# A change to a kernel

A Trainium2 kernel in raw Bass. Each change is traced through the code before it is run; then its result is given, and at the end why.

## The inputs

From the reference program:

~~~python
kernel_name = 'mk_sandwich_d1_jaxref_r4_ad9cb4'
~~~

The reference program's inputs, by name, type and shape:

~~~text
L0_attn_x: float32 [8, 1024, 256]
L0_attn_W_DQ: float32 [256, 64]
L0_attn_W_UQ: float32 [64, 256]
L0_attn_W_QR: float32 [64, 128]
L0_attn_W_DKV: float32 [256, 64]
L0_attn_W_UK: float32 [64, 256]
L0_attn_W_UV: float32 [64, 256]
L0_attn_W_KR: float32 [256, 8]
L0_attn_W_O: float32 [256, 256]
L0_ffn_integration_weight: float32 [256]
L0_ffn_mu: float32 [256]
L0_ffn_router_w1: float32 [256, 64]
L0_ffn_router_b1: float32 [64]
L0_ffn_router_w2: float32 [64, 8]
L0_ffn_router_b2: float32 [8]
L0_ffn_halt_w1: float32 [256, 64]
L0_ffn_halt_b1: float32 [64]
L0_ffn_halt_w2: float32 [64, 1]
L0_ffn_halt_b2: float32 [1]
L0_ffn_expert_w1: float32 [8, 512, 64]
L0_ffn_expert_b1: float32 [8, 64]
L0_ffn_expert_w2: float32 [8, 64, 768]
L0_ffn_expert_b2: float32 [8, 768]
L0_ffn_shared_w1: float32 [512, 64]
L0_ffn_shared_b1: float32 [64]
L0_ffn_shared_w2: float32 [64, 768]
L0_ffn_shared_b2: float32 [768]
L0_ffn_shared_weight: float32 []
L0_ffn_refine_w1: float32 [256, 512]
L0_ffn_refine_b1: float32 [512]
L0_ffn_refine_w2: float32 [512, 256]
L0_ffn_refine_b2: float32 [256]
~~~

## The kernel

This version passes the check below. Parts that the changes do not touch are left out, as marked.

~~~python
from contextlib import ExitStack
import numpy as np
import concourse.bass as bass
from concourse import mybir
F32 = mybir.dt.float32
F32R = mybir.dt.float32r
F16 = mybir.dt.float16
BF16 = mybir.dt.bfloat16
F8 = mybir.dt.float8e4
I8 = mybir.dt.int8
ALU = mybir.AluOpType
ACT = mybir.ActivationFunctionType
P = 128
BATCH, SEQ, D = 8, 1024, 256
TOKENS = BATCH * SEQ
TILES = SEQ // P
HEADS, HEAD, ROPE_DIM = 16, 16, 8
# ... lines 18 to 24 left out
BLOCK = 512
BT = BLOCK // P
EXPERTS, HIDDEN = 8, 64
# ... lines 28 to 31 left out
FULL = 3
EDGE, SHARED = 3, 4
def place(nc, start, tensors):
# ... lines 35 to 39 left out
class Late:
    WIDTH = 14592
    def __init__(self, nc, ctx):
        def sb(name, shape, dt=F32):
            return ctx.enter_context(nc.sbuf_tensor(name, shape, dt))
        self.start = -(-nc.sbuf_base // 32) * 32
        sb("late", [P, self.WIDTH + 8])
        shapes = (("w1", (2, 4, 5 * P)), ("w2", (2, FULL, G3)), ("w2y", (2, G3)), ("w2z", (2, G3)), ("ws2", (2, G3)), ("wr1", (2, 2, HIDDEN)))
        parts, end = place(nc, self.start, [(name, shape, F32R) for name, shape in shapes])
        self.w1, self.w2, self.w2y, self.w2z, self.ws2, self.wr1 = parts
        parts, _ = place(nc, self.start, [("raw_" + name, shape, F32) for name, shape in shapes])
# ... lines 51 to 56 left out
        self.br1 = sb("br1", [HIDDEN, 1])
        self.wr2 = sb("wr2", [HIDDEN, EXPERTS])
        self.br2 = sb("br2", [P, EXPERTS])
# ... lines 60 to 66 stand in the diff
        (self.raw_f1, self.raw_f2), _ = place(nc, self.start, [("raw_" + name, shape, F32) for name, shape in shapes])
        (self.bf2, self.iw), end = place(nc, end, [("bf2", (D,), F32), ("iw", (D,), F32)])
        assert end <= self.start + 4 * 2 * 4 * 5 * P
        self.bf1 = sb("bf1", [P, MC])
        self.shift = sb("shift_r", [P, TOKENS // BLOCK, BT])
# ... lines 72 to 76 left out
        self.row_scale = sb("row_scale", [P, 2, TOKENS // BLOCK, BT])
        self.rows = -(-nc.sbuf_base // 32) * 32
        self.xs = nc.alloc_sbuf_tensor_at("xs", [P, 4, BT, D], F32, offset=self.rows)
        self.x_first = self.xs[:, 0]
        self.y_last = nc.alloc_sbuf_tensor_at("y_last", [P, 4, D], F32, offset=self.rows + 4 * BT * D)
# ... lines 82 to 85 left out
    def refine_loads(self, W):
        out = [(self.raw_f1[:, 1], W["refine_w1"].rearrange("(k p) n -> p k n", p=P)),
               (self.raw_f2[:, 1], W["refine_w2"].rearrange("(m p) n -> p m n", p=P)),
# ... lines 89 to 95 stand in the diff
            out.append((dst[:, 0:384].rearrange("p (e h) -> p e h", e=6), W["expert_w1"][1:7, rows, :].rearrange("e p h -> p e h")))
            out.append((dst[:, 384:448], W["expert_w1"][0, rows, :]))
            out.append((dst[:, 448:512], W["expert_w1"][7, rows, :]))
            out.append((dst[:, 512:576], W["shared_w1"][rows]))
            if c < 2:
                out.append((dst[:, 576:640], W["halt_w1"][rows]))
        for m in range(FULL):
            out.append((self.raw_w2[:, 1, m], W["expert_w2"][2 * m + 1:2 * m + 3].rearrange("f h n -> (f h) n")))
            out.append((self.b1[:, m:m + 1], W["expert_b1"][2 * m + 1:2 * m + 3].rearrange("f h -> (f h)").unsqueeze(1)))
        for i, e in ((0, 0), (1, 7)):
            out.append((self.b1[64 * i:64 * i + 64, EDGE:EDGE + 1], W["expert_b1"][e].unsqueeze(1)))
            for r in (0, 64):
                out.append((self.raw_w2y[r:r + 64, i], W["expert_w2"][e]))
# ... lines 109 to 115 stand in the diff
            (self.raw_ws2[0:64, 0], W["shared_w2"]),
            (self.raw_ws2[64:128, 0], W["shared_w2"]),
            (self.raw_ws2[0:64, 1], W["shared_w2"]),
            (self.raw_ws2[64:65, 1], W["shared_b2"].unsqueeze(0)),
            (self.raw_ws2[96:97, 1], W["shared_b2"].unsqueeze(0)),
            (self.halt_w2[64:128], W["halt_w2"]),
            (self.halt_b2[:], W["halt_b2"].partition_broadcast(P)),
            (self.raw_wr1[:, 1], W["router_w1"].rearrange("(k p) h -> p k h", p=P)),
            (self.br1[:], W["router_b1"].unsqueeze(1)),
            (self.wr2[:], W["router_w2"]),
            (self.br2[:], W["router_b2"].partition_broadcast(P)),
            (self.mu[:], W["mu"].partition_broadcast(P)),
            (self.mu_col[:, 0:1], W["mu"][0:P].unsqueeze(1)),
            (self.mu_col[:, 1:2], W["mu"][P:2 * P].unsqueeze(1)),
            (self.share[:, 0:1], W["shared_weight"].partition_broadcast(P)),
            (self.lower_no[:], consts["lower_no"].partition_broadcast(P)),
        ]
        return out
def attention(nc, late, x_dram, consts_dram, w_dram, late_dram, x1_dram):
# ... lines 135 to 141 left out
    BLOCKS = 3
# ... lines 143 to 159 left out
    job_at = {}
    for b in range(BATCH):
        for t, (kind, half, i) in PROJECTION.items():
            job_at[(b - 1) * STEPS + t] = (kind, b, half, i)
        for t, (kind, half, i) in OUTPUT.items():
# ... lines 165 to 172 left out
    ON_ACT = ("XT", "LAT", "KH", "QH", "V", "OT", "OR")
    ON_DVE = ("XT", "LAT", "KR", "QR", "KH", "QH", "OT", "MU")
    act_value = {job: n + 1 for n, job in enumerate([job for job in jobs if job[0] in ON_ACT])}
    dve_value = {job: n + 1 for n, job in enumerate([job for job in jobs if job[0] in ON_DVE])}
    TICKS = range(-2 * STEPS, ALL_STEPS + STEPS)
    with ExitStack() as ctx:
        def sb(name, shape, dt=F32):
            return ctx.enter_context(nc.sbuf_tensor(name, shape, dt))
        def sem(name):
            return ctx.enter_context(nc.semaphore(name))
        psum = ctx.enter_context(nc.psum_tensor("psum_a", [P, 8, 512], F32))
        ACC_BANK, WORK_BANK = 4, 6
        ident = late.ident
        assert nc.sbuf_base <= late.rows
        v = nc.alloc_sbuf_tensor_at("v", [P, 2, TILES, heads, dh + 1], F32, offset=late.rows)
        sb("v_space", [P, late.rows - nc.sbuf_base + 4 * 2 * TILES * heads * (dh + 1)], I8)
        y = sb("y", [P, 4, D])
        early, end = place(nc, late.start, (
            ("x_in", (TILES, D), F32), ("xn_t", (2, 2, 512), F32R), ("latent_t", (2, 512), F32R), ("rope_a", (512,), F32),
            ("rope_b", (512,), F32), ("kq_parts", (2, 2, 2, 512), F16), ("q_rope_parts", (2, 512), F16), ("cos", (SEQ,), F32),
            ("sin", (SEQ,), F32), ("w_latent", (2, 2, 128), F32R), ("w_kr", (2, 2, 40), F32R), ("w_qr", (2, 2, heads * dr), F32R),
# ... lines 194 to 200 stand in the diff
        k_rope_a = sb("k_rope_a", [dr, 512])
        k_rope_b = sb("k_rope_b", [dr, 512])
        k_rope_parts = sb("k_rope_parts", [dr, 2, 512], F16)
        k_stack = sb("k_stack", [BLOCKS * (dh + dr), heads, SEQ], F16)
        q_stack = sb("q_stack", [BLOCKS * (dh + dr), heads, SEQ], F16)
# ... lines 206 to 264 left out
        late_cleared = sem("late_cleared")
        late_in = sem("late_in")
# ... lines 267 to 273 stand in the diff
        @block.sync
        def _(sp):
            sp.dma_start(x_in[:], x_v[0]).then_inc(x_loaded, 16)
            sp.dma_start(ident[:], consts_dram["ident"]).then_inc(ident_in, 16)
            for dst, src in ((raw_latent[:, :, 0:64], w_dram["W_DQ"].rearrange("(k p) n -> p k n", p=P)),
# ... lines 279 to 285 left out
                             (cos[:], consts_dram["cos"]), (sin[:], consts_dram["sin"])):
# ... lines 287 to 302 left out
            def load_stacks(b, g):
# ... lines 304 to 311 left out
                for i, part in enumerate(K_ORDER):
                    row = i * (dh + dr) + dh
                    sp.dma_start(k_stack[row:row + dr, hs, :],
                                 k_rope_dram[b % 2, part].unsqueeze(1).to_broadcast([dr, 4, SEQ])).then_inc(stacked[g], 16)
# ... lines 316 to 326 left out
            for w in range(-1, BATCH + 1):
# ... lines 328 to 340 left out
                if after + 1 < BATCH:
                    sp.wait_ge(job_done, number[("XT", after, 1, 1)] + 1)
# ... lines 343 to 351 left out
        def _(pool):
# ... lines 353 to 379 left out
            def add_residual(b, half):
# ... lines 381 to 383 left out
                rows = y_of(b, half)
                pool.tensor_tensor(rows[:], rows[:], x_res[:], ALU.add).then_inc(sum_ready, 1)
# ... lines 386 to 419 left out
        def _(act):
            def read_out(job):
                kind, b, half, i = job
                src = psum[:, WORK_BANK + number[job] % 2, :]
                act.wait_ge(job_done, number[job] + 1)
                if kind == "XT":
                    if (b, half) != (0, 0):
                        pb, ph = (b, 0) if half else (b - 1, 1)
                        act.wait_ge(job_done, number[("LAT", pb, ph, 0)] + 1)
                    dst = xn_t[:, 0, i]
                if kind == "LAT":
                    if (b, half) != (0, 0):
                        pb, ph = (b, 0) if half else (b - 1, 1)
                        act.wait_ge(job_done, number[("V", pb, ph, 1)] + 1)
                    act.activation(latent_t[0:64, 0], src[0:64], ACT.Copy)
                    dst, src = latent_t[64:128, 1], src[64:128]
                if kind in ("KH", "QH"):
                    if (b, half) != (0, 0):
                        act.wait_ge(scratch_written, 16 * SCRATCH_DMAS * (2 * b + half))
                    dst = kq_parts[:, 0 if kind == "KH" else 1, 0, i, :]
                if kind == "V":
                    if b >= 2:
                        act.wait_ge(pv_done, STEPS * (b - 1))
                    if b < 2:
                        act.wait_ge(cleared, 2)
                    t = 4 * half + 2 * i
                    dst = v[:, b % 2, t:t + 2, :, 0:dh]
                    src = src.rearrange("p (t h d) -> p t h d", t=2, d=dh)
                if kind == "OT":
                    if (b, half) != (0, 0):
                        pb, ph = (b, 0) if half else (b - 1, 1)
                        act.wait_ge(job_done, number[("OR", pb, ph, 1)] + 1)
                    dst = attn_t[:, 0, i]
                if kind == "OR":
                    if (b, half) == (BATCH - 1, 1):
                        act.wait_ge(pv_done, STEPS * b)
                    elif (b, half) != (0, 0):
                        act.wait_ge(x1_stored, 16 * (2 * b + half))
                    dst = y_of(b, half)[:, 2 * i:2 * i + 2, :]
                    src = src.rearrange("p (t n) -> p t n", t=2)
                act.activation(dst, src, ACT.Copy).then_inc(act_evac, 1)
# ... lines 461 to 468 left out
            def copy_acc(gci):
# ... lines 470 to 472 left out
                act.activation(acc_sb[:, gci % 2, :], psum[:, ACC_BANK + gci % 2, :], ACT.Copy).then_inc(acc_copied, 1)
# ... lines 474 to 484 left out
        def _(dve):
# ... lines 486 to 544 left out
            def read_out(job):
                kind, b, half, i = job
                src = psum[:, WORK_BANK + number[job] % 2, :]
                cols = slice(512 * half, 512 * half + 512)
                if kind == "MU":
                    dve.wait_ge(late_in, 16 * len(late_loads))
                    dve.wait_ge(job_done, number[job] + 1)
                    dve.tensor_tensor(late.b1[:], late.b1[:], src[:, 0:5], ALU.add)
                    dve.tensor_tensor(late.br1[:], late.br1[:], src[0:HIDDEN, 5:6], ALU.add).then_inc(dve_evac, 1)
                    return
                if kind == "KR":
                    dve.wait_ge(job_done, number[job] + 1)
                    if (b, half) != (0, 0):
                        dve.wait_ge(k_rope_read, 2 * b + half)
                    dve.tensor_tensor(k_rope_a[:], src[0:dr], cos[0:dr, cols], ALU.mult)
                    dve.tensor_tensor(k_rope_b[:], src[32:32 + dr], sin[32:32 + dr, cols], ALU.mult).then_inc(dve_evac, 1)
                    return
                if kind == "QR":
                    dve.wait_ge(job_done, number[job] + 1)
                    if i == 0 and (b, half) != (0, 0):
                        dve.wait_ge(q_rope_read, 2 * b + half)
                    dst, table = ((rope_a, cos), (rope_b, sin))[i]
                    dve.tensor_tensor(dst[:], src, table[:, cols], ALU.mult).then_inc(dve_evac, 1)
                    return
                if kind == "XT":
                    hi, lo = xn_t[:, 0, i].bitcast(F32), xn_t[:, 1, i]
                if kind == "LAT":
                    dve.wait_ge(act_evac, act_value[job])
                    dve.tensor_tensor(latent_t[64:128, 0], src[0:64], latent_t[0:64, 0].bitcast(F32), ALU.subtract)
                    dve.tensor_tensor(latent_t[0:64, 1], src[64:128], latent_t[64:128, 1].bitcast(F32), ALU.subtract).then_inc(dve_evac, 1)
                    return
                if kind in ("KH", "QH"):
                    f = 0 if kind == "KH" else 1
                    hi, lo = kq_parts[:, f, 0, i, :], kq_parts[:, f, 1, i, :]
                if kind == "OT":
                    hi, lo = attn_t[:, 0, i].bitcast(F32), attn_t[:, 1, i]
                dve.wait_ge(act_evac, act_value[job])
                dve.tensor_tensor(lo, src, hi, ALU.subtract).then_inc(dve_evac, 1)
# ... lines 583 to 605 left out
            def y_normalize(b, half):
                dve.wait_ge(y_rstd_ready, 2 * b + half + 1)
                for t in range(4):
                    rows = y_of(b, half)[:, t, :]
                    last = dve.tensor_scalar(rows, rows, y_mean[:, t:t + 1], y_rstd[:, t:t + 1], ALU.subtract, ALU.mult)
                last.then_inc(y_ready, 1)
            def split_late(step):
                w1, w2, w2y, w2z, ws2, wr1 = late.w1, late.w2, late.w2y, late.w2z, late.ws2, late.wr1
                raw_w1, raw_w2, raw_z, raw_s2, raw_r1 = late.raw_w1, late.raw_w2, late.raw_w2z, late.raw_ws2, late.raw_wr1
                bias_rows = ((0, slice(96, 96 + EXPERTS)), (1, slice(32, 32 + EXPERTS)))
# ... lines 616 to 623 stand in the diff
                if step == 1:
                    last = dve.tensor_copy(w1[:, 0], raw_w1[:, 1])
                if step == 2:
                    last = dve.tensor_copy(w2[:, 0], raw_w2[:, 1])
                if step == 3:
                    dve.tensor_copy(wr1[:, 0], raw_r1[:, 1])
                    dve.tensor_copy(ws2[:, 0], raw_s2[:, 0])
                    for i, rows in bias_rows:
                        last = dve.tensor_copy(late_up[rows], raw_z[rows, i])
                if step == 4:
                    for i, rows in bias_rows:
                        dve.tensor_tensor(raw_z[rows, i], raw_z[rows, i], late_up[rows].bitcast(F32), ALU.subtract)
                    for i, rows in ((0, slice(0, 64)), (1, slice(64, 128))):
                        last = dve.tensor_tensor(raw_z[rows, i], raw_z[rows, i], w2y[rows, i].bitcast(F32), ALU.subtract)
# ... lines 638 to 660 left out
            def first_normalize():
# ... lines 662 to 665 left out
                                             ALU.subtract, ALU.mult)
                then_wait(last)
# ... lines 668 to 673 stand in the diff
                    first_stats()
                if tick == X_FIRST_TICK + 3:
                    first_normalize()
                if SPLIT_TICK <= tick < SPLIT_TICK + late.SPLITS:
                    split_late(tick - SPLIT_TICK)
# ... lines 679 to 686 stand in the diff
                            y_row_stats(w - 1, half, t - first)
                        if t == first + 2:
                            y_moments(w - 1, half)
                        if t == first + 4:
# ... lines 691 to 699 left out
        def _(pe):
# ... lines 701 to 708 left out
            def bank_free(job):
                if number[job] >= 2:
                    before = jobs[number[job] - 2]
                    if before[0] in ON_DVE:
                        pe.wait_ge(dve_evac, dve_value[before])
                    else:
                        pe.wait_ge(act_evac, act_value[before])
            def run(job):
                kind, b, half, i = job
                bank = psum[:, WORK_BANK + number[job] % 2, :]
# ... lines 719 to 723 left out
                if kind in ("KR", "LAT"):
                    w = w_kr if kind == "KR" else w_latent
                    out = bank[0:40] if kind == "KR" else bank
                    for k in range(2):
                        pe.wait_ge(dve_evac, dve_value[("XT", b, half, k)])
# ... lines 729 to 739 left out
                if kind == "V":
                    for n in range(2):
                        rows = slice(128 * (2 * i + n), 128 * (2 * i + n) + 128)
# ... lines 743 to 749 left out
                if kind == "OR":
                    for n in range(2):
                        rows = slice(128 * (2 * i + n), 128 * (2 * i + n) + 128)
# ... lines 753 to 758 left out
            def mean_column(m):
                job = ("MU", BATCH - 1, 0, 0)
                bank = psum[:, WORK_BANK + number[job] % 2, :]
                if m == 0:
                    pe.wait_ge(late_in, 16 * len(late_loads))
# ... lines 764 to 814 left out
def mixture(nc, late, x1_dram, w_dram, xf_dram):
    blk_v = x1_dram.rearrange("(i t p) d -> i p t d", p=P, t=BT)
    xf_v = xf_dram.rearrange("(i t p) d -> i p t d", p=P, t=BT)
    BLOCKS = TOKENS // BLOCK
    SLOTS = 3
    XS, MASKS = 4, 3
    mean, rstd = late.row_scale[:, 0], late.row_scale[:, 1]
    groups = [(0, 0)] + [g for k in range(BLOCKS - 1) for g in ((k + 1, 0), (k, 1))] + [(BLOCKS - 1, 1)]
# ... lines 823 to 826 left out
    def beside(gi):
        if gi == 0:
            return "first", 1
        if gi % 2 == 1:
            return ("second", gi // 2) if gi + 1 < len(groups) else ("none", 0)
        return ("first", gi // 2 + 1) if gi // 2 + 1 < BLOCKS else ("second", BLOCKS - 1)
    def hid_set(k, it):
        return 1 - it if (k, it) in ((0, 0), (BLOCKS - 1, 1)) else it
    def first_x(k):
# ... lines 836 to 843 stand in the diff
            return [first_x(k)] + first_layer(k)
        if kind == "second":
            x_t = [("XT", k, 1, c) for c in range(4)]
            early = 2 if 0 < k < BLOCKS - 1 else 0
            return [x_t[:early], x_t[early:], [("H", k, 1, SHARED), ("H", k, 1, EDGE), ("H", k, 1, 0)],
                    [("HT", k, 1, 0), ("H", k, 1, 1), ("H", k, 1, 2)]]
# ... lines 850 to 853 left out
        for t in range(BT):
            order += [("slot", BT * gi + t, s) for s in range(SLOTS)] + behind[t]
# ... lines 856 to 864 stand in the diff
    GELS = 3
    gel_turn = {job: n for n, job in enumerate(hidden)}
    lower_value, made = {}, 0
    for job in hidden:
        made += 2 if job[3] == EDGE else 1
        lower_value[job] = made
    shared = [job for job in jobs if job[0] == "H" and job[3] == SHARED]
    shared_turn = {job: n for n, job in enumerate(shared)}
    with ExitStack() as ctx:
        def sb(name, shape, dt=F32):
            return ctx.enter_context(nc.sbuf_tensor(name, shape, dt))
        def sem(name):
            return ctx.enter_context(nc.semaphore(name))
        psum = ctx.enter_context(nc.psum_tensor("psum_f", [P, 8, 512], F32))
        B_BANK, AG_BANK = 3, 5
        soft_psum = psum[:, B_BANK:B_BANK + 2, :].rearrange("p a n -> p (a n)")
# ... lines 881 to 887 stand in the diff
        soft_b = sb("soft_b", [P, 2, SLOTS, D])
        hid = nc.alloc_sbuf_tensor_at("hid", [P, 2, 2, 5, BLOCK], F32R, offset=nc.sbuf_base)
        late.xf = nc.alloc_sbuf_tensor_at("xf", [P, 4, BT, D], F32, offset=nc.sbuf_base + 4 * 2 * 5 * BLOCK)
        late.xf_start = nc.sbuf_base + 4 * 2 * 5 * BLOCK
        sb("hid_space", [P, 4 * 2 * 2 * 5 * BLOCK], I8)
        half_neg = sb("half_neg_f", [P, BT])
# ... lines 894 to 900 stand in the diff
        picked = sb("picked", [P, 2, 2, 2, 4, P], F32R)
        gates = sb("gates", [P, 2, SLOTS, 2 * D])
        terms = sb("terms", [P, SLOTS, 2, D])
        router_h = sb("router_h", [HIDDEN, BLOCK])
# ... lines 905 to 912 left out
        lg_in = sb("lg_in", [P, BT, EXPERTS])
        lg = sb("lg", [P, BT, EXPERTS])
        above = sb("above", [P, BT, EXPERTS, EXPERTS])
        level = sb("level", [P, BT, EXPERTS, EXPERTS])
        rank = sb("rank", [P, BT, EXPERTS])
        chosen = sb("chosen", [P, BT, EXPERTS])
        earlier = sb("earlier", [P, BT, EXPERTS])
        cleared = sem("f_cleared")
        split_step = sem("f_split_step")
# ... lines 922 to 927 stand in the diff
        rstd_ready = sem("f_rstd_ready")
        xn_ready = sem("f_xn_ready")
        job_done = sem("f_job_done")
        act_read = sem("f_act_read")
        dve_read = sem("f_dve_read")
# ... lines 933 to 944 left out
        def bank(job):
            return psum[:, number[job] % 3, :]
        def job_ready(eng, job):
            eng.wait_ge(job_done, number[job] + 1)
        def act_took(eng, job):
            eng.wait_ge(act_read, act_value[job])
        def dve_took(eng, job):
            eng.wait_ge(dve_read, dve_value[job])
        def bank_read(eng, job):
            (dve_took if on_dve(job) else act_took)(eng, job)
# ... lines 955 to 958 left out
        def _(sp):
            for k in (2, 3, 1):
# ... lines 961 to 967 stand in the diff
                        sp.dma_start(dst, src).then_inc(late.f_in, 16)
                    n = first_unit[k - 1, 1] + BT - 1
# ... lines 970 to 975 left out
                if k + XS < BLOCKS:
                    sp.wait_ge(xf_stored[k % XS], 16 * (k // XS + 1))
                    sp.dma_start(xs[:, k % XS], blk_v[k + XS]).then_inc(x_loaded[k % XS], 16)
# ... lines 979 to 984 stand in the diff
                pool.wait_ge(stats_ready, k)
                pool.tensor_tensor(rstd[:, k], veps[:], half_neg[:], ALU.pow).then_inc(rstd_ready, 1)
            def lower_parts(job):
                _, k, it, m = job
                act_took(pool, job)
# ... lines 990 to 998 left out
            for m in (EDGE, *range(FULL)):
                lower_parts(("H", 0, 0, m))
            x_scale(1)
            for n in range(UNITS):
                gi, t = divmod(n, BT)
                kind, k = beside(gi)
                hidden_jobs = [job for job in fills(gi)[1 + t] if job in gel_turn] if t < BT - 1 else []
                if t == 3 and kind == "first" and k + 1 < BLOCKS:
# ... lines 1007 to 1010 left out
        def _(act):
# ... lines 1012 to 1014 left out
            def read_out(job):
                kind, k, it, i = job
                src = bank(job)
                job_ready(act, job)
                if kind == "XT":
                    act.activation(ctx_t[:, 0, i], src, ACT.Copy, scale=-1.0 if i < 2 else 1.0).then_inc(act_read, 1)
                if kind == "RT":
                    act.activation(router_h[:], src[0:HIDDEN], ACT.Gelu, bias=br1[:]).then_inc(act_read, 1)
                if kind == "LG":
                    if k > 0:
                        act.wait_ge(onehot_ready, k)
# ... lines 1026 to 1034 stand in the diff
                        act.wait_ge(shared_lower_made, turn)
                    b = b1[:, SHARED:SHARED + 1]
                    act.activation(gel[:, GELS], src, ACT.Gelu, bias=b)
                    act.activation(shid[0:64, hid_set(k, it), 1], src[0:64], ACT.Gelu, bias=b[0:64])
                    act.activation(shid[0:64, hid_set(k, it), 0], src[0:64], ACT.Gelu, bias=b[0:64]).then_inc(act_read, 1)
                if kind == "H" and i != SHARED:
                    turn = gel_turn[job]
                    if turn >= GELS:
                        act.wait_ge(lower_made, lower_value[hidden[turn - GELS]])
                    b = b1[:, i:i + 1]
                    up, low = hid[:, hid_set(k, it), 0], hid[:, hid_set(k, it), 1]
                    act.activation(gel[:, turn % GELS], src, ACT.Gelu, bias=b)
                    if i == EDGE:
                        act.activation(up[0:64, 0], src[0:64], ACT.Gelu, bias=b[0:64])
                        act.activation(low[64:128, 4], src[0:64], ACT.Gelu, bias=b[0:64])
                        act.activation(low[0:64, 0], src[64:128], ACT.Gelu, bias=b[64:128])
                        act.activation(up[64:128, 4], src[64:128], ACT.Gelu, bias=b[64:128]).then_inc(act_read, 1)
                    else:
                        act.activation(up[:, 1 + i], src, ACT.Gelu, bias=b).then_inc(act_read, 1)
            def gate(n, s):
                it = unit_of(n)[1]
                first = D if it == 0 else 0
# ... lines 1057 to 1061 left out
            def softplus(n, slots):
                act.wait_ge(slot_done, SLOTS * n + slots.stop)
                if n == 0:
                    act.wait_ge(late.x1_stored, 16 * BLOCKS)
# ... lines 1066 to 1086 left out
        def _(dve):
# ... lines 1088 to 1093 left out
            def first_values():
                dve.memset(onehot[:], 0.0)
                after(dve.memset(terms[:], 0.0))
                zeros = terms[:].rearrange("p s a n -> p (s a n)")[:, 0:BLOCK]
# ... lines 1098 to 1134 left out
            def x_lower(k, it, c):
                job = ("XT", k, it, c)
                act_took(dve, job)
                dve.scalar_tensor_tensor(out=ctx_t[:, 1, c], in0=bank(job), scalar=-1.0 if c < 2 else 1.0,
                                         in1=ctx_t[:, 0, c].bitcast(F32), op0=ALU.mult, op1=ALU.subtract).then_inc(dve_read, 1)
# ... lines 1140 to 1143 left out
            def route(k):
                act_took(dve, ("LG", k, 0, 0))
                other = lg[:].unsqueeze(2).to_broadcast([P, BT, EXPERTS, EXPERTS])
                own = lg[:].unsqueeze(3).to_broadcast([P, BT, EXPERTS, EXPERTS])
                before = lower_no[:].unsqueeze(1).to_broadcast([P, BT, EXPERTS, EXPERTS])
                first, second = onehot[:, :, 0:EXPERTS], onehot[:, :, 64:64 + EXPERTS]
                then_wait(dve.tensor_tensor(lg[:], lg_in[:], br2[:].unsqueeze(1).to_broadcast([P, BT, EXPERTS]), ALU.add))
                dve.tensor_tensor(above[:], other, own, ALU.is_gt)
                then_wait(dve.tensor_tensor(level[:], other, own, ALU.is_ge))
# ... lines 1153 to 1156 left out
                then_wait(dve.tensor_tensor(level[:], chosen[:].unsqueeze(2).to_broadcast([P, BT, EXPERTS, EXPERTS]), before, ALU.mult))
                then_wait(dve.tensor_reduce(earlier[:], level[:], mybir.AxisListType.X, ALU.add))
                if k > 0:
                    job_ready(dve, ("MT", k - 1, 0, 0))
                dve.scalar_tensor_tensor(out=first, in0=earlier[:], scalar=0.0, in1=chosen[:], op0=ALU.is_equal, op1=ALU.mult)
# ... lines 1162 to 1164 left out
                then_wait(dve.tensor_tensor(rank[:], first, second, ALU.subtract))
# ... lines 1166 to 1171 left out
            def coefficients(k, it):
                act_took(dve, ("HT", k, it, 0))
                h, c = haltv[:, hid_set(k, it)], coef[:, hid_set(k, it)]
                then_wait(dve.tensor_scalar(h[:, 1], h[:, 0], 0.5, 0.5, ALU.mult, ALU.add))
                then_wait(dve.tensor_tensor(c[:, 0], alpha[:, k % 2], h[:, 1].unsqueeze(2).to_broadcast([P, BT, SLOTS]), ALU.mult))
                then_wait(dve.tensor_scalar(c[:, 1], c[:, 0], -0.5 * HALF_STEP, None, ALU.mult))
# ... lines 1178 to 1198 stand in the diff
                    for part, done in ((0, upper_picked), (1, lower_picked)):
                        if (t, s, part) == (0, 0, 1):
                            dve.wait_ge(lower_made, lower_value[("H", k, it, FULL - 1)])
                        first = part if s == 0 else 1 - part
                        dve.tensor_tensor(picked[:, n % 2, s, part], hid[:, hid_set(k, it), part, first:first + 4, tile_of(t)].bitcast(F32),
                                          masks[:, k % MASKS, s, first:first + 4, tile_of(t)], ALU.mult).then_inc(done, 1)
            def integrate(n):
# ... lines 1206 to 1212 left out
                def wide(a):
                    return a.unsqueeze(1).to_broadcast([P, SLOTS, D])
# ... lines 1215 to 1218 left out
                if it == 0:
                    then_wait(dve.tensor_tensor(q, sp_b, c.unsqueeze(2).to_broadcast([P, SLOTS, D]), ALU.mult))
# ... lines 1221 to 1258 left out
            first_values()
            x_row_stats(1)
# ... lines 1261 to 1267 stand in the diff
            for c in range(2):
                x_lower(1, 0, c)
            pick(0)
            pick(1)
            for n in range(UNITS):
# ... lines 1273 to 1280 stand in the diff
                    pick(n + 2)
                if t == 0 and kind == "second":
                    for c in range(2 if 0 < k < BLOCKS - 1 else 0, 4):
                        x_lower(k, 1, c)
                if t == 1 and kind == "first":
                    mask_columns(k)
                if next_kind == "first":
                    for c in range(2):
                        x_lower(next_k, 0, c)
                if next_kind == "second" and 0 < next_k < BLOCKS - 1:
# ... lines 1291 to 1296 left out
                if kind == "first":
# ... lines 1298 to 1313 left out
        def _(pe):
            pe.wait_ge(late.split, late.SPLITS)
            def bank_free(job):
                if number[job] >= 3:
                    bank_read(pe, jobs[number[job] - 3])
# ... lines 1319 to 1330 left out
            def run(job):
# ... lines 1332 to 1336 left out
                if kind == "XT":
# ... lines 1338 to 1341 left out
                    bank_free(job)
                    src = xs[:, k % XS] if i < 2 else vs[:, k % 2]
                    for t in range(BT):
                        if it == 1:
                            pe.wait_ge(unit_done, first_unit[k, 0] + t + 1)
                        last = pe.transpose(bank(job)[:, tile_of(t)], src[:, t, P * (i % 2):P * (i % 2) + P], ident[:])
                if kind == "LG":
                    act_took(pe, ("RT", k, 0, 0))
                    bank_free(job)
                    for t in range(BT):
                        last = pe.matmul(bank(job)[:, EXPERTS * t:EXPERTS * t + EXPERTS], router_h[:, tile_of(t)], wr2[:],
                                         start=True, stop=True)
                if kind == "HT":
                    act_took(pe, ("H", k, it, SHARED))
                    bank_free(job)
                    for t in range(BT):
                        last = pe.matmul(bank(job)[:, t:t + 1], gel[64:128, GELS, tile_of(t)], halt_w2[64:128], start=True, stop=True)
                if kind == "MT":
                    pe.wait_ge(onehot_ready, k + 1)
# ... lines 1361 to 1372 stand in the diff
                tok = tile_of(t)
                soft_out = soft_psum[:, D * s:D * s + D]
# ... lines 1375 to 1386 left out
                if s == 0:
                    if n == 0:
                        pe.wait_ge(weights_ready, 1)
                    if t == 0:
                        pe.wait_ge(shared_lower_made, shared_turn[("H", k, it, SHARED)] + 1)
# ... lines 1392 to 1421 left out
def refine(nc, late, x1_dram, xf_dram, out_dram):
# ... lines 1423 to 1425 left out
    BLOCKS = TOKENS // BLOCK
    mean, rstd = late.row_scale[:, 0], late.row_scale[:, 1]
    BUFS, AHEAD = 6, 4
# ... lines 1429 to 1439 left out
    with ExitStack() as ctx:
        def sb(name, shape, dt=F32):
            return ctx.enter_context(nc.sbuf_tensor(name, shape, dt))
        def sem(name):
            return ctx.enter_context(nc.semaphore(name))
        psum = ctx.enter_context(nc.psum_tensor("psum_r", [P, 8, 512], F32))
# ... lines 1446 to 1468 left out
        act_read = sem("r_act_read")
        dve_read = sem("r_dve_read")
# ... lines 1471 to 1479 left out
        def bank(job):
            return psum[:, number[job] % 8, :]
        def job_ready(eng, job):
            eng.wait_ge(job_done, number[job] + 1)
        block = ctx.enter_context(nc.Block())
        @block.sync
        def _(sp):
# ... lines 1487 to 1509 left out
            for q in range(BUFS):
                sp.wait_ge(stored[q], 16 * len(range(q, BLOCKS, BUFS)))
        @block.gpsimd
        def _(pool):
            pool.memset(half_neg[:], -0.5).then_inc(cleared, 1)
            pool.wait_ge(cleared, 1)
            for k in range(BLOCKS + 3):
                if k < BLOCKS:
                    for m in range(MC)[:2]:
                        pool.wait_ge(act_read, act_value[("H", k, m)])
# ... lines 1520 to 1524 left out
                if k < BLOCKS:
                    for m in range(MC)[2:]:
                        pool.wait_ge(act_read, act_value[("H", k, m)])
# ... lines 1528 to 1533 left out
        def _(act):
# ... lines 1535 to 1551 left out
            for k in range(-1, BLOCKS + 2):
                if k + 1 < BLOCKS:
                    for c in range(2):
                        job_ready(act, ("XT", k + 1, c))
                        act.activation(ctx_t[:, (k + 1) % 2, 0, c], bank(("XT", k + 1, c)), ACT.Copy, scale=-1.0).then_inc(act_read, 1)
                if 0 <= k < BLOCKS:
                    base(k)
                    for m in range(MC):
# ... lines 1560 to 1563 left out
                        act.activation(hid[:, k % 2, 0, m], bank(("H", k, m)), ACT.Gelu, bias=bf1[:, m:m + 1]).then_inc(act_read, 1)
# ... lines 1565 to 1567 left out
        def _(dve):
# ... lines 1569 to 1574 left out
            def x_lower(k):
                for c in range(2):
                    dve.wait_ge(act_read, act_value[("XT", k, c)])
                    dve.scalar_tensor_tensor(out=ctx_t[:, k % 2, 1, c], in0=bank(("XT", k, c)), scalar=-1.0,
                                             in1=ctx_t[:, k % 2, 0, c].bitcast(F32), op0=ALU.mult, op1=ALU.subtract).then_inc(dve_read, 1)
# ... lines 1580 to 1583 left out
            def add_refined(k):
                dve.wait_ge(biased, k + 1)
                for i in range(2):
                    job = ("RF", k, i)
                    job_ready(dve, job)
                    rows = y[:, k % BUFS, 2 * i:2 * i + 2, :]
                    dve.tensor_tensor(rows, bank(job).rearrange("p (t n) -> p t n", n=D), rows, ALU.add).then_inc(dve_read, 1)
                dve.wait_ge(dve_read, dve_value[("RF", k, 1)])
# ... lines 1592 to 1616 left out
        def _(pe):
            pe.wait_ge(late.f_split, 4)
            for job in order:
                kind, k, i = job
                out = bank(job)
                if number[job] >= 8:
                    before = order[number[job] - 8]
                    if before[0] == "H":
                        pe.wait_ge(act_read, act_value[before])
                    else:
                        pe.wait_ge(dve_read, dve_value[before])
# ... lines 1628 to 1631 left out
                if kind == "H":
                    cols = slice(P * i, P * i + P)
                    for c in range(2):
                        pe.wait_ge(dve_read, dve_value[("XT", k, c)])
# ... lines 1636 to 1639 left out
                if kind == "RF":
                    pe.wait_ge(lower_made, MC * (k + 1))
                    for n in range(2):
                        t = 2 * i + n
                        rows = slice(P * t, P * t + P)
                        for m in range(MC):
                            up, low = hid[:, k % 2, 0, m, rows], hid[:, k % 2, 1, m, rows]
# ... lines 1647 to 1650 left out
def rope_tables():
    inv = np.float32(10000.0) ** (-np.arange(0, ROPE_DIM, 2, dtype=np.float32) / np.float32(ROPE_DIM))
    ang = np.arange(SEQ, dtype=np.float32)[None, :] * inv[:, None]
    cos = np.repeat(np.cos(ang), 2, axis=0)
    sin = np.repeat(np.sin(ang), 2, axis=0)
    sin[0::2] = -sin[0::2]
    up = np.float32(QK_UP)
    return np.tile(cos, (HEADS, 1)).astype(np.float32) * up, np.tile(sin, (HEADS, 1)).astype(np.float32) * up
def kernel(**inputs):
# ... lines 1660 to 1662 left out
    arrays = {}
    def given(name, a):
# ... lines 1665 to 1680 stand in the diff
        a = np.asarray(a)
        a = a.reshape(a.shape or (1,))
        if name.startswith("L0_ffn_"):
            ffn_w[name[len("L0_ffn_"):]] = given(name, a)
        elif name != "L0_attn_x":
            attn_w[name[len("L0_attn_"):]] = given(name, a)
    x1 = nc.dram_tensor("x1_scratch", (TOKENS, D), F32, kind="Internal").ap()
    xf = nc.dram_tensor("xf_scratch", (TOKENS, D), F32, kind="Internal").ap()
    out = nc.dram_tensor("out", (TOKENS, D), F32, kind="ExternalOutput").ap()
    with ExitStack() as ctx:
        late = Late(nc, ctx)
        attention(nc, late, x, consts, attn_w, ffn_w, x1)
# ... lines 1693 to 1696 left out
~~~

## The check

Each version is built for the chip and then run in the instruction-level simulator with its race detector on. The run must end, and the outputs must be finite and agree with the reference within bounds. A version can fail by a data race, a semaphore race, a deadlock, NaN or inf, wrong values, a read of memory that it has not written, or a refusal by the build. The simulator fills memory that was never written with NaN and refuses most reads of bytes that still belong to an earlier tile.

## Change 1, to the kernel above

~~~diff
--- before.py
+++ after.py
@@ -60,7 +60,6 @@
         self.mu = sb("mu_all", [P, D])
         self.mu_col = sb("mu_col", [P, 2])
         self.share = sb("share", [P, 4])
-        self.spread_w = sb("spread_w", [P, 5, P], BF16)
         self.lower_no = sb("lower_no", [P, EXPERTS, EXPERTS])
         shapes = (("wf1", (2, 2, 2 * D)), ("wf2", (2, MC, D)))
         (self.wf1, self.wf2), end = place(nc, self.start, [(name, shape, F32R) for name, shape in shapes])
@@ -89,7 +88,7 @@
                (self.bf2[:], W["refine_b2"].partition_broadcast(P)),
                (self.iw[:], W["integration_weight"].partition_broadcast(P))]
         return out + [(self.bf1[:, m:m + 1], W["refine_b1"][P * m:P * m + P].unsqueeze(1)) for m in range(MC)]
-    def loads(self, W, consts, tmp):
+    def loads(self, W, consts):
         out = []
         for c in range(4):
             rows, dst = slice(P * c, P * c + P), self.raw_w1[:, 1, c]
@@ -109,7 +108,6 @@
             out.append((self.raw_w2z[64 * i:64 * i + 64, i], W["expert_w2"][e]))
             for r in ((64, 96), (0, 32))[i]:
                 out.append((self.raw_w2z[r:r + EXPERTS, i], W["expert_b2"]))
-            out.append((tmp[64 * i:64 * i + EXPERTS, 0:5 * P].rearrange("p (i n) -> p i n", i=5), consts["spread"][i]))
         out += [
             (self.b1[0:64, SHARED:SHARED + 1], W["shared_b1"].unsqueeze(1)),
             (self.b1[64:128, SHARED:SHARED + 1], W["halt_b1"].unsqueeze(1)),
@@ -194,7 +192,6 @@
             ("w_q", (2, D), F32R), ("w_kv", (2, 2, D), F32R)))
         assert end <= late.start + 4 * late.WIDTH
         x_in, xn_t, latent_t, rope_a, rope_b, kq_parts, q_rope_parts, cos, sin, w_latent, w_kr, w_qr, w_q, w_kv = early
-        late_raw = sb("late_raw", [P, 5 * P])
         late_up = sb("late_up", [P, G3], F32R)
         w_o = sb("w_o", [P, 2, 2, D], F32R)
         tri = sb("tri", [P, 4, P])
@@ -267,7 +264,7 @@
         x_first_in = sem("x_first_in")
         x_first_stats = sem("x_first_stats")
         x_first_rstd = sem("x_first_rstd")
-        late_loads = late.loads(late_dram, consts_dram, late_raw)
+        late_loads = late.loads(late_dram, consts_dram)
         block = ctx.enter_context(nc.Block())
         N_WEIGHTS = 14
         POOL_STEPS_HALF = 5
@@ -616,8 +613,6 @@
                 if step == 0:
                     dve.wait_ge(late_in, 16 * len(late_loads))
                     dve.tensor_scalar(late.halt_b2[:], late.halt_b2[:], 0.5, None, ALU.mult)
-                    for r in (0, 64):
-                        dve.tensor_copy(late.spread_w[r:r + EXPERTS], late_raw[r:r + EXPERTS].rearrange("p (i n) -> p i n", i=5))
                     last = dve.tensor_copy(w2y[:], late.raw_w2y[:])
                 else:
                     dve.wait_ge(late.split, step)
@@ -668,6 +663,8 @@
                 dve.tensor_tensor(x[:], late.mu[:].unsqueeze(1).to_broadcast([P, BT, D]), x[:], ALU.subtract).then_inc(late.x_first_ready, 1)
             for tick in TICKS:
                 w, t = tick // STEPS, tick % STEPS
+                if tick - 2 in job_at and job_at[tick - 2][0] in ON_DVE:
+                    read_out(job_at[tick - 2])
                 if 0 <= tick - 1 < ALL_STEPS:
                     clip(tick - 1)
                 if tick == X_FIRST_TICK:
@@ -679,8 +676,6 @@
                 for gci in range(ALL_ACCS):
                     if last_tick(gci) + PV_LAG + 3 == tick:
                         divide(gci)
-                if tick - 2 in job_at and job_at[tick - 2][0] in ON_DVE:
-                    read_out(job_at[tick - 2])
                 if 0 <= w - 1 < BATCH:
                     for half, first in ((0, 8), (1, 20)):
                         if t in (first, first + 1):
@@ -836,8 +831,8 @@
         return [("XT", k, 0, 0), ("XT", k, 0, 1)]
     def first_layer(k):
         return [[("RT", k, 0, 0), ("H", k, 0, SHARED), ("LG", k, 0, 0), ("H", k, 0, EDGE)],
-                [("HT", k, 0, 0), ("H", k, 0, 0), ("H", k, 0, 1), ("MT", k, 0, 0), ("SP", k, 0, 0)],
-                [("SP", k, 0, 1), ("SP", k, 0, 3), ("H", k, 0, 2)] + [("SP", k, 0, i) for i in (5, 2, 7, 4, 9, 6, 8)]]
+                [("HT", k, 0, 0), ("H", k, 0, 0), ("H", k, 0, 1), ("MT", k, 0, 0)],
+                [("H", k, 0, 2)]]
     def fills(gi):
         kind, k = beside(gi)
         if kind == "first":
@@ -856,9 +851,9 @@
     jobs = [item for item in order if item[0] != "slot"]
     number = {job: n for n, job in enumerate(jobs)}
     def on_act(job):
-        return job[0] in ("XT", "RT", "H", "LG", "HT") or job[0] == "SP" and job[3] % 2 == 0
+        return job[0] in ("XT", "RT", "H", "LG", "HT")
     def on_dve(job):
-        return job[0] in ("XT", "MT") or job[0] == "SP" and job[3] % 2 == 1
+        return job[0] in ("XT", "MT")
     act_value = {job: n + 1 for n, job in enumerate([job for job in jobs if on_act(job)])}
     dve_value = {job: n + 1 for n, job in enumerate([job for job in jobs if on_dve(job)])}
     hidden = [job for job in jobs if job[0] == "H" and job[3] != SHARED]
@@ -881,7 +876,7 @@
         ident, w1, w2, w2y, w2z, ws2, wr1 = late.ident, late.w1, late.w2, late.w2y, late.w2z, late.ws2, late.wr1
         b1, br1, wr2, br2 = late.b1, late.br1, late.wr2, late.br2
         halt_w2, halt_b2, mu, mu_col, share = late.halt_w2, late.halt_b2, late.mu, late.mu_col, late.share
-        spread_w, lower_no = late.spread_w, late.lower_no
+        lower_no = late.lower_no
         assert nc.sbuf_base <= late.rows
         xs = late.xs
         sb("xs_space", [P, late.rows - nc.sbuf_base + 4 * XS * BT * D], I8)
@@ -894,7 +889,7 @@
         one_gelu = sb("one_gelu", [P, 2])
         vs = sb("vs", [P, 2, BT, D])
         masks = sb("masks", [P, MASKS, 2, 5, BLOCK], F8)
-        mask_cols = sb("mask_cols", [P, BLOCK], BF16)
+        mask_cols = sb("mask_cols", [P, 2, BLOCK], F8)
         shid = sb("shid", [P, 2, 2, BLOCK], F32R)
         ctx_t = sb("ctx_t", [P, 2, 4, BLOCK], F32R)
         gel = sb("gel", [P, GELS + 1, BLOCK])
@@ -922,6 +917,11 @@
         weights_ready = sem("f_weights_ready")
         share_tanh = sem("f_share_tanh")
         x_loaded = [sem(f"f_x_loaded{q}") for q in range(XS)]
+        masks_cleared = sem("f_masks_cleared")
+        masks_written = sem("f_masks_written")
+        masks_in = [sem(f"f_masks_in{q}") for q in range(MASKS)]
+        MASK_DMAS = 12
+        mask_dram = nc.dram_tensor("mask_scratch", (2, 2, EXPERTS, BLOCK), F8, kind="Internal").ap()
         xf_stored = late.xf_stored
         refine_loads = late.refine_loads(w_dram)
         stats_ready = sem("f_stats_ready")
@@ -961,7 +961,30 @@
                 if k == 1:
                     sp.wait_ge(late.x1_stored, 16 * BLOCKS)
                 sp.dma_start(xs[:, k], blk_v[k]).then_inc(x_loaded[k], 16)
+            def spread_masks(k):
+                dve_took(sp, ("MT", k, 0, 0))
+                if k >= 2:
+                    sp.wait_ge(masks_in[(k - 2) % MASKS], 16 * MASK_DMAS * ((k - 2) // MASKS + 1))
+                for s in range(2):
+                    sp.dma_start(mask_dram[k % 2, s], mask_cols[64 * s:64 * s + EXPERTS, k % 2]).then_inc(masks_written, 16)
+                sp.wait_ge(masks_written, 16 * 2 * (k + 1))
+                into, done = masks[:, k % MASKS], masks_in[k % MASKS]
+                for s, own, rows in ((0, 0, (64, 96)), (1, 7, (0, 32))):
+                    chosen_dram = mask_dram[k % 2, s]
+                    for h in range(2):
+                        sp.dma_start(into[64 * h:64 * h + 64, s, 1:4],
+                                     chosen_dram[1 + h:7 + h:2].unsqueeze(0).to_broadcast([64, FULL, BLOCK])).then_inc(done, 16)
+                    near, far = (0, 4) if s == 0 else (4, 0)
+                    sp.dma_start(into[:, s, far], chosen_dram[own].partition_broadcast(P)).then_inc(done, 16)
+                    sp.dma_start(into[64 * s:64 * s + 64, s, near], chosen_dram[own].partition_broadcast(64)).then_inc(done, 16)
+                    for r in rows:
+                        sp.dma_start(into[r:r + EXPERTS, s, near], chosen_dram).then_inc(done, 16)
+            sp.wait_ge(masks_cleared, 1)
+            for k in range(2):
+                spread_masks(k)
             for k in range(BLOCKS):
+                if k + 2 < BLOCKS:
+                    spread_masks(k + 2)
                 if k == BLOCKS - 1:
                     job_ready(sp, ("H", k, 1, FULL - 1))
                     for dst, src in refine_loads:
@@ -979,6 +1002,8 @@
         @block.gpsimd
         def _(pool):
             pool.memset(one_gelu[:], 0.0)
+            pool.memset(masks[:, :, 0, 0].bitcast(F32), 0.0)
+            pool.memset(masks[:, :, 1, 4].bitcast(F32), 0.0).then_inc(masks_cleared, 1)
             pool.memset(half_neg[:], -0.5).then_inc(cleared, 1)
             pool.wait_ge(cleared, 1)
             def x_scale(k):
@@ -1026,9 +1051,6 @@
                     act.activation(lg_in[:], src[:, 0:BT * EXPERTS].rearrange("p (t e) -> p t e", t=BT), ACT.Copy).then_inc(act_read, 1)
                 if kind == "HT":
                     act.activation(haltv[:, hid_set(k, it), 0], src[:, 0:BT], ACT.Tanh, bias=halt_b2[:], scale=0.5).then_inc(act_read, 1)
-                if kind == "SP":
-                    s, place = divmod(i, 5)
-                    act.activation(masks[:, k % MASKS, s, place], src, ACT.Copy, saturate=False).then_inc(act_read, 1)
                 if kind == "H" and i == SHARED:
                     turn = shared_turn[job]
                     if turn > 0:
@@ -1178,21 +1200,15 @@
             def mask_columns(k):
                 job = ("MT", k, 0, 0)
                 job_ready(dve, job)
-                if k > 0:
-                    job_ready(dve, ("SP", k - 1, 0, 9))
-                dve.tensor_copy(mask_cols[:], bank(job)).then_inc(dve_read, 1)
-            def spread_rows(k, places):
-                for i in places:
-                    job = ("SP", k, 0, i)
-                    job_ready(dve, job)
-                    s, place = divmod(i, 5)
-                    dve.tensor_copy(masks[:, k % MASKS, s, place], bank(job), saturate=False).then_inc(dve_read, 1)
+                if k >= 2:
+                    dve.wait_ge(masks_written, 16 * 2 * (k - 1))
+                dve.tensor_copy(mask_cols[:, k % 2], bank(job), saturate=False).then_inc(dve_read, 1)
             def pick(n):
                 k, it, t = unit_of(n)
                 if t == 0:
                     act_took(dve, ("H", k, it, FULL - 1))
-                    act_took(dve, ("SP", k, 0, 8))
-                    dve_took(dve, ("SP", k, 0, 9))
+                    if it == 0:
+                        dve.wait_ge(masks_in[k % MASKS], 16 * MASK_DMAS * (k // MASKS + 1))
                 for s in range(2):
                     if n >= 2:
                         dve.wait_ge(slot_done, SLOTS * (n - 2) + s + 2)
@@ -1261,7 +1277,6 @@
             shared_lower(0, 0)
             route(0)
             mask_columns(0)
-            spread_rows(0, (1, 3, 5, 7, 9))
             x_normalize(1)
             expert_shares(0)
             coefficients(0, 0)
@@ -1273,8 +1288,6 @@
                 gi, t = divmod(n, BT)
                 kind, k = beside(gi)
                 next_kind, next_k = beside(gi + 1) if t == 3 and gi + 1 < len(groups) else ("none", 0)
-                if t == 2 and kind == "first":
-                    spread_rows(k, (1, 3, 5, 7, 9))
                 if t == 2:
                     integrate(n)
                 if n + 2 < UNITS:
@@ -1361,12 +1374,6 @@
                     bank_free(job)
                     for t in range(BT):
                         last = pe.transpose(bank(job)[:, tile_of(t)], onehot[:, t, :], ident[:])
-                if kind == "SP":
-                    s, place = divmod(i, 5)
-                    dve_took(pe, ("MT", k, 0, 0))
-                    bank_free(job)
-                    last = pe.matmul(bank(job), spread_w[64 * s:64 * s + EXPERTS, place, :], mask_cols[64 * s:64 * s + EXPERTS, :],
-                                     start=True, stop=True)
                 last.then_inc(job_done, 1)
             def second_layer(n, s):
                 k, it, t = unit_of(n)
@@ -1665,16 +1672,8 @@
         arrays[name + "_dram"] = np.ascontiguousarray(a)
         return nc.dram_tensor(name + "_dram", arrays[name + "_dram"].shape, F32, kind="ExternalInput").ap()
     cos, sin = rope_tables()
-    spread = np.zeros((2, EXPERTS, 5, P), np.float32)
-    for e in range(1, 7):
-        spread[:, e, (e + 1) // 2, HIDDEN * ((e - 1) % 2):HIDDEN * ((e - 1) % 2) + HIDDEN] = 1.0
-    for e in range(EXPERTS):
-        spread[0, e, 0, [64 + e, 96 + e]] = 1.0
-        spread[1, e, 4, [e, 32 + e]] = 1.0
-    spread[0, 0, 0, 0:64] = spread[0, 0, 4] = 1.0
-    spread[1, 7, 4, 64:128] = spread[1, 7, 0] = 1.0
     consts = {"ident": given("ident", np.eye(P, dtype=np.float32)), "cos": given("cos", cos), "sin": given("sin", sin),
-              "spread": given("spread", spread), "lower_no": given("lower_no", np.tril(np.ones((EXPERTS, EXPERTS), np.float32), -1))}
+              "lower_no": given("lower_no", np.tril(np.ones((EXPERTS, EXPERTS), np.float32), -1))}
     x = given("x", np.asarray(inputs["L0_attn_x"]).reshape(TOKENS, D))
     attn_w, ffn_w = {}, {}
     for name, a in inputs.items():
~~~

### Trace

1. The diff, in order.
 - Late: `spread_w` goes (5·128·2 = 1280 B per partition).
 - `loads` loses `tmp` and two DMAs.
 - Attention: `late_raw` goes (2560 B), and so do the two copies in `split_late(0)`. On DVE, `read_out(job_at[tick - 2])` moves from after `divide` to before `clip(tick - 1)`.
 - Mixture: the ten SP matmul jobs per block go, with their ACT and DVE readers, and `on_act`/`on_dve` shrink.
 - `mask_cols` becomes `[P, 2, BLOCK]` F8.
 - New names: `masks_cleared`, `masks_written`, `masks_in[0..2]` and `mask_dram` (2, 2, 8, 512).
 - sync gets `spread_masks`; gpsimd gets two memsets of `masks`; `mask_columns` and `pick` get new waits.
 - The host array `spread` goes.

2. Do the DMAs reproduce the removed matrix? For s=0, h=0 the slice `1:7:2` gives experts 1, 3, 5 on partitions 0–63, places 1–3. For h=1, `2:8:2` gives 2, 4, 6 on 64–127. The old code put e at place (e+1)//2 and half (e-1)%2, which is the same. Expert 0 goes to place 4 on all partitions and to place 0 on 0–63; rows 64–71 and 96–103 of place 0 get all eight experts. For s=1, expert 7 goes to place 0 everywhere and to place 4 on 64–127, with rows 0–7 and 32–39. This equals the old constants. The twelve destinations are disjoint.

3. Which bytes does no DMA write? Place 0 of s=0 on 72–95 and 104–127, and place 4 of s=1 on 8–31 and 40–63. `masks[:, :, 0, 0]` and `masks[:, :, 1, 4]` are zeroed in all three buffers, and later DMAs never touch those rows. The increment sits on the second memset only. Each Q7 core handles its own partitions in sequence, and the Trainium skill on GPSIMD says completion needs all eight cores, so the first memset is covered too. sync waits `masks_cleared >= 1` before any mask DMA. The F8 view is [P, 3, 512]; as F32 each run is 128 words and the outer step of 5120 B divides by 4. The operand is SBUF, legal for GPSIMD.

4. Counts. Each s gives 2 + 1 + 1 + 2 = 6 DMAs, so 12, equal to `MASK_DMAS`. Block 0 brings `masks_in[0]` to 192, and `pick(0)` waits 16·12·1 = 192. Block 3 waits 384. Can block 3's increments satisfy block 0's wait? `spread_masks(2)` waits `masks_in[0] >= 192` before block 3 is issued. `masks_written` reaches 32(k+1) per block, and sync waits for the full sum each time, so no partial fill from another block counts. The DMA rule of full increments is met.

5. `mask_dram` reuse: block k writes slot k%2 only after `masks_in[(k - 2) % MASKS]` shows all reads of block k−2 ended. The DRAM read after write is gated by `masks_written >= 32(k+1)`, which is needed since one queue does not order a DMA's read after an earlier DMA's write. `mask_cols` reuse: for k=2, DVE waits 32, the end of block 0's two stores; for k=3, 64. Those values cannot come from a later block, since block k−1 is issued only after sync saw 32(k−1).

6. `masks` reuse: block 3 overwrites buffer 0. sync first waits `dve_took(sp, ("MT", 3, 0, 0))`. `mask_columns(3)` runs in group 4, `beside(4)` = ("first", 3). Block 0's last picks belong to group 2, and run at most two units ahead. VectorE is strict FIFO by the Trainium skill's tensor page, so that increment follows them. Picks with it=1 have no wait of their own: group (k, 1) comes after (k, 0) in the same DVE stream, which already waited. Closed.

7. Does sync stall in a circle? Before the loop it does blocks 0 and 1. Block 0 needs MT(0), copied in the DVE prelude before `pick(0)`. Block 1 needs `mask_columns(1)` in group 0, t=1; its first pick is at t=2 of that group. In iteration k, block k+2 is spread after MT(k+2), in group 2k+2 = (k, 1). The store lines of iteration k are left out; a store of block k can be ready only after group (k, 1), so the spread ahead of it does not need it. Loading x for k+4 is used only from group 2k+4. The earlier loads for blocks 2, 3, 1 wait only on `x1_stored`, which attention's stores feed.

8. PSUM banks with the shorter job list. In a "first" fill the jobs end H0, H1, MT, H2, then the next XT0, XT1, XT2, XT3. XT0 waits for H1, XT1 for MT (DVE, t=1), XT2 for H2, XT3 for XT0, whose `x_lower` is at t=3. MT itself lands three after HT (HT, H0, H1, MT), read by ACT. No job waits on a later reader. DVE's increment order is XT and MT in job order: MT at t=1, then `x_lower` at t=3, so `dve_value` agrees.

9. Waits that go with the removals. `job_ready(dve, ("SP", k - 1, 0, 9))` guarded `mask_cols`; step 5 replaces it. `act_took` and `dve_took` of SP in `pick` guarded `masks`; `masks_in` replaces them. `late_in` targets use `len(late_loads)`, so two fewer DMAs adjust by themselves.

10. Addresses. `late.rows` falls by 1280 B. Attention's `v`, `y`, `y_last` and mixture's `xs`, `soft_b` are all placed relative to it: y at rows+17408..21504 lies under `soft_b` at rows+16384..22528, guarded by `softplus` waiting `x1_stored`. The relation is unchanged. `mask_cols` stays 1024 B. Space shrinks.

11. The moved `read_out`. Does a job of tick−2 depend on DVE work later in the same tick? OT depends on `divide`; a `divide` issued at the same tick already came behind `clip(tick - 1)`, hence needing later PE work if scores follow the tick. LAT, KH, QH, XT and OT also wait `act_evac`. If ACT put work needing `clip(tick - 1)` ahead of that readout, a circle would form. ACT's loop is left out, so this cannot be closed from print. MU waits `late_in`, which its own PE job also waits on. The moved writes go to `xn_t`, `latent_t`, `kq_parts`, `attn_t`, rope buffers and late biases; the printed `split_late` and `y_normalize` do not touch those bytes at that point.

12. Weighing: the riskiest new access is the DMA overwrite of `masks[:, k % MASKS]`, closed by `dve_took(sp, ("MT", k, 0, 0))`, with reads closed by `dve.wait_ge(masks_in[k % MASKS], ...)`. The leftover doubts are the ACT order behind the moved readout, which would be a hang, and the F8-to-F32 view in the memset. No printed line shows a fault, so the forecast is a pass.

Verdict before the run: it passes the check (chance of passing: 80 in 100).

### Result

The version passed the check. It also gave the right result on a Trainium2 chip.

## Why change 1 passed

A near version failed with a data race:

~~~text
RaceCondition: Serialization hazard (Pool instruction with Q7 core 4 writing SBUF partitions 64-79 then Pool instruction with Q7 core 0 writing SBUF partitions 64-79): the earlier instruction is Pool instruction #152 and engine Pool is only synchronized with Pool instructions through #151 when the current instruction issues; two Q7 cores both reading, or both writing, the same 16 SBUF partitions at the same time can corrupt data and hang the Pool engine (seen on trn2 hardware). Make the Pool engine wait for the earlier instruction's completion before it issues the current one.
Earlier instruction:
I-13065 :  PL Memset out=[dt.float32@one_gelu_set:[[2, 128], [1, 2]]] mode=Const constant=0 
[cut]
~~~

From that version to this one:

~~~diff
--- before.py
+++ after.py
@@ -1003,6 +1003,6 @@
         def _(pool):
             pool.memset(one_gelu[:], 0.0)
-            pool.memset(masks[64:128, :, 0, 0].bitcast(F32), 0.0)
-            pool.memset(masks[0:64, :, 1, 4].bitcast(F32), 0.0).then_inc(masks_cleared, 1)
+            pool.memset(masks[:, :, 0, 0].bitcast(F32), 0.0)
+            pool.memset(masks[:, :, 1, 4].bitcast(F32), 0.0).then_inc(masks_cleared, 1)
             pool.memset(half_neg[:], -0.5).then_inc(cleared, 1)
             pool.wait_ge(cleared, 1)
~~~

All four Pool memsets that open the mixture section start at partition 0: `one_gelu[:]`, `masks[:, :, 0, 0]`, `masks[:, :, 1, 4]` and `half_neg[:]`. Each Q7 core therefore rewrites only its own 16 partitions, in its own order, and since the four share no bytes, no wait is needed between them.

The near version wrote `masks[64:128, :, 0, 0]`. Cores count from the operand's start partition, so core 0 takes partitions 64–79, which core 4 had just been given by the `one_gelu` memset. Nothing between them made Pool wait. The message names exactly that: core 4 then core 0, both writing partitions 64–79, with `one_gelu` as the earlier instruction. The later one is cut off, but of the opening memsets only `masks[64:128, :, 0, 0]` starts at partition 64 and so puts core 0 there. The rule comes from the message and the settled core map; the GPSIMD page adds that consecutive Pool instructions are no barrier between cores.

The full-partition form also clears rows that the DMAs later write. That is safe because sync waits `sp.wait_ge(masks_cleared, 1)` before any mask DMA, and the increment sits on the second memset. The mask buffers are then refilled behind `dve_took(sp, ("MT", k, 0, 0))` and read behind `dve.wait_ge(masks_in[k % MASKS], ...)`.

The trace in hindsight. The forecast was right. Step 3 touched the deciding place: "Each Q7 core handles its own partitions in sequence". It did not say that this rests on all starts being partition 0, and step 12 ranked a DMA overwrite as riskier.

Step 7, "The earlier loads for blocks 2, 3, 1 wait only on `x1_stored`", is false: the wait stands under `if k == 1`, so blocks 2 and 3 have no such wait. Step 8, "XT0, whose `x_lower` is at t=3", fails for second-iteration blocks 0 and 15, where `range(2 if 0 < k < BLOCKS - 1 else 0, 4)` puts it at t == 0. Neither alters the verdict.

The counts 192, 384, 32(k+1), 17408 and 22528 recompute. Step 11 rested on the left-out ACT loop; the run settles its hang doubt, and the F8 view doubt in step 12.

To carry over. When neighbouring Pool instructions touch the same partitions with no wait between them, compare their start partitions: a different start hands the same 16 partitions to a different Q7 core, while equal starts keep each core on its own.
